# A change to a kernel

A Trainium2 kernel in raw Bass. Each change is traced through the code before it is run; then its result is given, and at the end why.

## The inputs

From the reference program:

~~~python
kernel_name = 'mk_decoder_postln_d2_seqx_r8_f0a696'
~~~

The reference program's inputs, by name, type and shape:

~~~text
x: float32 [2, 256, 256]
ctx_2048: float32 [2, 512, 256]
mask_BxS2_bk0: bool [2, 512]
L0_attn_W_qkv: float32 [768, 256]
L0_attn_W_out: float32 [256, 256]
L0_ffn_gate_w: float32 [8, 256]
L0_ffn_W: float32 [256, 256]
L0_ffn_atoms: float32 [64, 2048]
L0_ffn_expert_atom_weights: float32 [8, 64]
L0_ffn_importance: float32 [8, 2048]
L0_ffn_mask_idx: int32 [2048]
L1_attn_Wq: float32 [256, 256]
L1_attn_Wk: float32 [256, 256]
L1_attn_Wv: float32 [256, 256]
L1_attn_Wo: float32 [256, 256]
L1_xattn_Wq: float32 [256, 256]
L1_xattn_bq: float32 [256]
L1_xattn_Wkv: float32 [256, 512]
L1_xattn_bkv: float32 [512]
L1_xattn_Wp: float32 [256, 256]
L1_xattn_bp: float32 [256]
L1_ffn_w_gate: float32 [256, 64]
L1_ffn_w_shared_up: float32 [256, 128]
L1_ffn_w_shared_down: float32 [64, 256]
L1_ffn_w_up: float32 [64, 256, 64]
L1_ffn_w_down: float32 [64, 32, 256]
~~~

## The kernel

This version passes the check below. Parts that the changes do not touch are left out, as marked.

~~~python
import math
from contextlib import ExitStack
import numpy as np
import concourse.bass as bass
from concourse import mybir
from concourse.alu_op_type import AluOpType as ALU
ACT = mybir.ActivationFunctionType
AX = mybir.AxisListType
F32 = mybir.dt.float32
BF16 = mybir.dt.bfloat16
I32 = mybir.dt.int32
I16 = mybir.dt.int16
U32 = mybir.dt.uint32
U8 = mybir.dt.uint8
P = 128
B, S, D = 2, 256, 256
N = B * S
TT = N // P
DC = D // P
M = 512
MT = M // P
KT = B * MT
EPS_LN = 1e-5
EPS_LIN = 1e-9
E0, NA, NS = 8, 64, 2048
SJ = NS // P
# ... lines 27 to 38 left out
STAGES = 6
# ... lines 40 to 44 left out
def build(nc, t, out):
    with ExitStack() as ctx:
        def sb(name, shape, dt=F32):
            return ctx.enter_context(nc.sbuf_tensor(name, shape, dt))
        sems = {}
        def sem(name):
            if name not in sems:
                sems[name] = ctx.enter_context(nc.semaphore(name))
            return sems[name]
        ps = ctx.enter_context(nc.psum_tensor("ps", [P, 8 * 512], F32))
        def bank(k, n=1):
            return ps[:, 512 * k:512 * (k + n)]
        x_tok = [sb("x_even", [P, TT, D]), sb("x_odd", [P, TT, D])]
        xT = [sb("xT_even", [P, DC, N]), sb("xT_odd", [P, DC, N])]
        res = sb("res", [P, TT, D])
        stats = sb("stats", [P, TT, 6])
        meanvar = sb("meanvar", [P, TT, 2])
# ... lines 62 to 68 stand in the diff
        mask_u8 = sb("mask_u8", [P, B, M], U8)
        mask_add = sb("mask_add", [P, B, M])
        valid = sb("valid", [P, B])
        w_ffn0 = sb("w_ffn0", [P, DC, D])
        w_router0 = sb("w_router0", [P, DC, E0])
        wq1 = sb("wq1", [P, DC, D])
        wk1 = sb("wk1", [P, DC, D])
        wv1 = sb("wv1", [P, DC, D])
        wo1 = sb("wo1", [P, DC, D])
# ... lines 78 to 84 left out
        w_router1 = sb("w_router1", [P, DC, E1])
        w_su = sb("w_su", [P, DC, 2 * HS])
        w_sd = sb("w_sd", [HS, D])
        ident = sb("ident", [P, P])
        ident_b = sb("ident_b", [P, P], BF16)
        tri_b = sb("tri_b", [P, P], BF16)
        ones_b = sb("ones_b", [P, P], BF16)
        keep_state = sb("keep_state", [P, N])
        iota_row = sb("iota_row", [P, D])
# ... lines 94 to 99 stand in the diff
        head_rows = sb("head_rows", [H1, D])
        small = sb("small", [P, 2048])
        area = {"a": sb("area_a", [P, 12288]), "b": sb("area_b", [P, 14336])}
        taken = {"small": 0}
        area["small"] = small
        def carve(where, at, shape, dt=F32, rows=P):
            words = math.prod(shape) * mybir.dt.size(dt) // 4
            assert at + words <= area[where].shape[1], (where, at, shape)
            v = area[where][0:rows, at:at + words]
            if dt != F32:
                v = v.bitcast(dt)
            if len(shape) == 2:
                v = v.rearrange("p (a b) -> p a b", a=shape[0])
            if len(shape) == 3:
                v = v.rearrange("p (a b c) -> p a b c", a=shape[0], b=shape[1])
            return v
        def tiny(shape, dt=F32):
# ... lines 117 to 124 stand in the diff
        k_sum = carve("a", 7 * N, [N])
        phi_q = carve("a", 8 * N, [N])
        den = carve("a", 9 * N, [N])
        num = carve("a", 10 * N, [N])
        lin = carve("a", 11 * N, [DC, N])
        s2 = carve("a", 8 * N, [TT, M])
        p2 = carve("a", 0, [TT, M])
        pT2 = carve("a", 4 * M, [TT, MT, P])
        mx2, nb2, z2, rz2 = tiny([TT]), tiny([TT]), tiny([TT]), tiny([TT])
# ... lines 134 to 139 stand in the diff
        weighted = carve("b", 4 * NS + SJ * D, [NS], rows=E0)
        idx_col = sb("idx_col", [P, SJ], I32)
        row_id = tiny([SJ])
        mix = tiny([NA])[0:E0]
        mix_z = tiny([3])[0:E0]
        mixT = tiny([E0])[0:NA]
        vals = carve("a", 0, [2, N])
        prod = carve("a", 2 * N, [2, N])
# ... lines 148 to 162 left out
        kx = carve("a", 17 * N, [KT, D])
# ... lines 164 to 171 left out
        ivh = carve("b", 14 * N, [KT * HX, PAIR], BF16)
# ... lines 173 to 178 left out
        kam, ksc, krs = tiny([KT, HX]), tiny([KT, HX]), tiny([KT, HX])
# ... lines 180 to 184 left out
        pTx = carve("a", DC * E1 * 2 * HE + 3 * B * M, [2, KT * P], BF16)
# ... lines 186 to 203 left out
        def proj(i):
            return bank(6 + i // 2)[:, D * (i % 2):D * (i % 2) + D]
# ... lines 206 to 220 left out
            count = [0]
            def link(ins):
                count[0] += 1
                ins.then_inc(sem(name), 1)
                eng.wait_ge(sem(name), count[0])
            return link
        @block.sync
        def _(sp):
# ... lines 229 to 248 stand in the diff
            load("wq1", wq1[:], t["wq1"].rearrange(two, p=P), of="stage4")
            load("wk1", wk1[:], t["wk1"].rearrange(two, p=P), of="stage4")
            load("wv1", wv1[:], t["wv1"].rearrange(two, p=P), of="stage4")
            load("wo1", wo1[:], t["wo1"].rearrange(two, p=P), of="stage4")
            load("wqx", wqx[:], t["wqx"].rearrange(two, p=P), of="stage5")
            load("wpx", wpx[:], t["wpx"].rearrange(two, p=P), of="stage5")
            load("bqx", bqx[:], t["bqx"], of="stage5")
            load("bpx", bpx[:], t["bpx"], of="stage5")
            load("w_router1", w_router1[:], t["w_router1"].rearrange(two, p=P), of="stage6")
            load("w_su", w_su[:], t["w_su"].rearrange(two, p=P), of="stage6")
            load("w_sd", w_sd[:], t["w_sd"], of="stage6")
            if STAGES >= 6:
                sp.wait_ge(sem("qTx_ps"), HX // 2)
                load("w_up", w_up.rearrange("p c k h -> p (c k h)"), t["w_up"])
                sp.wait_ge(sem("px_ready"), TT * HX)
                sp.wait_ge(sem("ox_ps"), TT * HX)
                load("w_down", w_down, t["w_down"].rearrange("(g p) d -> p g d", p=P))
            for i in range(TT):
                sp.wait_ge(sem(f"x_ready{STAGES}"), i + 1)
                sp.dma_start(out[i * P:(i + 1) * P, :], x_tok[STAGES % 2][:, i, :]).then_inc(sem("out_done"), 16)
            sp.wait_ge(sem("out_done"), 16 * TT)
        @block.gpsimd
        def _(pool):
            link = linker(pool, "pool_chain")
            def select(buf, pattern, base, mult, op, fill):
                return pool.affine_select(out=buf, in_=buf, compare_op=op, fill=fill, base=base,
                                          pattern=pattern, channel_multiplier=mult)
            pool.iota(part_id[:], [[P, DC]], base=0, channel_multiplier=1, allow_small_or_imprecise_dtypes=True)
# ... lines 277 to 281 left out
            link(pool.iota(iota_row[:], [[1, D]], base=0, channel_multiplier=0, allow_small_or_imprecise_dtypes=True))
            pool.sem_inc(sem("first_const_ready"), 1)
# ... lines 284 to 306 left out
            pool.sem_inc(sem("const_ready"), 1)
            def linear_numerator(c):
                pool.wait_ge(sem("sums_ready"), c + 1)
                if c:
                    pool.wait_ge(sem("lin_ready"), c)
                pool.tensor_tensor(out=num, in0=phi_q, in1=kv_sum, op=ALU.mult).then_inc(sem("num_ready"), 1)
            def inverse_deviation(n, i):
                pool.wait_ge(sem("var_ready"), nth(n, i))
# ... lines 315 to 324 stand in the diff
                s = k % 2
                pool.wait_ge(sem("kr_ready"), k + 1)
                z = ks[:, s, :].rearrange("p (h d) -> p h d", h=HX)
                r = kr[:, s, :].rearrange("p (h d) -> p h d", h=HX)
                rest = kres[:, s, :].rearrange("p (h d) -> p h d", h=HX)
                part = kstack[:, s, :].rearrange("p (h w) -> p h w", h=HX)
                scale = ksc[:, k, :].unsqueeze(2).broadcast_to([P, HX, DHX])
                pool.tensor_tensor(out=z, in0=r, in1=scale, op=ALU.mult).then_inc(sem("ks_ready"), 1)
                pool.wait_ge(sem("ks_ready"), k + 1)
                if k >= 2:
                    pool.wait_ge(sem("kTx_ps"), k - 1)
                link(pool.tensor_copy(part[:, :, 0:DHX], z))
                link(pool.tensor_tensor(out=rest, in0=z, in1=part[:, :, 0:DHX], op=ALU.subtract))
                link(pool.tensor_copy(part[:, :, DHX:2 * DHX], rest))
# ... lines 339 to 344 stand in the diff
                    for k in range(KT):
                        stack_keys(k)
                if n == 5:
                    pool.wait_ge(sem("x_ready4"), TT)
                    pool.memset(qTx, 0.0).then_inc(sem("qTx_cleared"), 1)
                    pool.wait_ge(sem("in_stage5"), 4 * 16)
                    pool.wait_ge(sem("xT_ps"), nth(4, TT - 1))
                    pool.tensor_tensor(out=x_tok[0][:], in0=x_tok[0][:], in1=bpx[:].unsqueeze(1).broadcast_to([P, TT, D]),
                                       op=ALU.add).then_inc(sem("bias_added"), 1)
                    for u in range(TT * HX):
                        pool.wait_ge(sem("maxx_ready"), u + 1)
                        pool.tensor_scalar(nbx[:, u:u + 1], mxx[:, u:u + 1], -1.0, math.log(255.0),
                                           ALU.mult, ALU.add).then_inc(sem("biasx_ready"), 1)
                        if u > HX and u % HX == NORM_AT - 1:
                            inverse_deviation(5, u // HX - 1)
                for i in range(TT - 1 if n == 5 else 0, TT):
                    inverse_deviation(n, i)
                if n == 3 and STAGES > 3:
                    pool.wait_ge(sem("x_ready3"), TT)
                    pool.memset(v1, 0.0).then_inc(sem("v1_cleared"), 1)
                    pool.memset(ivh, 0.0).then_inc(sem("ivh_cleared"), 1)
# ... lines 366 to 382 stand in the diff
            for v in range(DC * B):
                c, half = divmod(v, B)
                act.wait_ge(sem("vTx_ps"), v + 1)
                act.activation(vTx[:, c, half * M:(half + 1) * M], bank(6 + v % 2), ACT.Identity,
                               bias=bvx[:, c:c + 1]).then_inc(sem("vTx_ready"), 1)
# ... lines 388 to 393 stand in the diff
                    slot = bank(4 + i % 2)[:, 0:D].rearrange("p (c t) -> p c t", c=DC)
                    act.activation(xT[n % 2][:, :, i * P:(i + 1) * P], slot, ACT.Copy).then_inc(sem(f"xT_ready{n}"), 1)
            def stage2():
                for i in range(TT):
                    act.wait_ge(sem("nb2_ready"), i + 1)
                    act.activation(p2[:, i, :], s2[:, i, :], ACT.Exp, bias=nb2[:, i:i + 1], scale=1.0 / 16,
                                   accum_out=z2[:, i:i + 1]).then_inc(sem("p2_ready"), 1)
                    if i:
# ... lines 402 to 406 left out
            def stage3():
                act.wait_ge(sem("xT_ready2"), TT)
                act.activation(x_parts[0], xT[0][:], ACT.Copy).then_inc(sem("x_high_ready"), 1)
                act.wait_ge(sem("gap0_ready"), 1)
                act.activation(exp0, gap0, ACT.Exp).then_inc(sem("exp0_ready"), 1)
                act.wait_ge(sem("gate0T_ps"), 1)
                act.activation(gate0T, bank(0)[0:E0, :], ACT.Copy).then_inc(sem("gate0T_ready"), 1)
                for j in range(SJ + 2):
                    if j < SJ:
# ... lines 416 to 424 left out
            def stage4():
# ... lines 426 to 431 left out
                for u in range(TT * H1 // HU):
# ... lines 433 to 437 left out
                    for j in range(HU):
                        a = act.activation(unit_p1(u)[:, j, 0:nk, :], s1[u % 2][:, j, 0:nk * P].rearrange("p (b k) -> p b k", b=nk),
                                           ACT.Exp, bias=nmx1[:, u % 2, j:j + 1], scale=-1.0,
                                           accum_out=z1[:, i, HU * g + j:HU * g + j + 1])
                    a.then_inc(sem("p1_ready"), 1)
            def stage5():
# ... lines 444 to 450 left out
                for u in range(TT * HX):
# ... lines 452 to 455 left out
                    act.activation(px[:, u % PX, :], sx[:, u % 3, :], ACT.Exp, bias=nbx[:, u:u + 1],
# ... lines 457 to 483 left out
            def stage6():
                act.wait_ge(sem("score1_ps"), 1)
                act.activation(score1.rearrange("p i e -> p (i e)"), bank(7)[:, 0:TT * E1], ACT.Sigmoid).then_inc(sem("score1_ready"), 1)
# ... lines 487 to 500 left out
            for n in range(1, STAGES + 1):
                if n > 1:
                    unit[n]()
                if n < STAGES:
                    to_xT(n)
        @block.tensor
        def _(pe):
            def dense(dst, lhsT, rhs, start=True, stop=True, **kw):
                for c in range(DC):
# ... lines 510 to 521 stand in the diff
            pe.wait_ge(sem("in_ctxT"), 16)
            pe.wait_ge(sem("in_keys"), 3 * 16)
            for v in range(DC * B):
                c, half = divmod(v, B)
                if v == 1:
                    pe.wait_ge(sem("mixT_ready"), 1)
                if v >= 2:
                    pe.wait_ge(sem("vTx_ready"), v - 1)
                dense(bank(6 + v % 2), lambda d: wkvx[:, d, D + c * P:D + (c + 1) * P],
                      lambda d: ctxT[:, d, half * M:(half + 1) * M]).then_inc(sem("vTx_ps"), 1)
            pe.wait_ge(sem("exp_ready"), 1)
            pe.wait_ge(sem("phi_ready"), 1)
            def keys(k):
                if k >= 2:
                    pe.wait_ge(sem("kx_out"), k - 1)
                dense(bank(k % 2)[:, 0:D], lambda d: ctxT[:, d, k * P:(k + 1) * P], lambda d: wkvx[:, d, 0:D]).then_inc(sem("kx_ps"), 1)
# ... lines 538 to 554 stand in the diff
                    if i >= 2:
                        pe.wait_ge(sem(f"xT_ready{n}"), i - 1)
                    for c in range(DC):
                        mm = pe.transpose(bank(4 + i % 2)[:, c * P:(c + 1) * P], x_tok[n % 2][:, i, c * P:(c + 1) * P], ident[:])
                    mm.then_inc(sem("xT_ps"), 1)
# ... lines 560 to 569 stand in the diff
                pe.wait_ge(sem("xT_ready1"), TT)
                for i in range(TT + 1):
                    if i < TT:
                        pe.wait_ge(sem("p2_ready"), i + 1)
                        if i >= 2:
                            pe.wait_ge(sem("pT2_ready"), i - 1)
                        for k in range(MT):
                            mm = pe.transpose(bank(4 + i % 2)[:, k * P:(k + 1) * P], p2[:, i, k * P:(k + 1) * P], ident[:])
                        mm.then_inc(sem("pT2_ps"), 1)
                    if i < NS // 512:
                        mix_atoms(i)
                    if i:
                        b = (i - 1) // (TT // B)
                        pe.wait_ge(sem("pT2_ready"), i)
                        for k in range(MT):
                            mm = pe.matmul(proj(i - 1), pT2[:, i - 1, k, :], ctx_tok[:, b * MT + k, :],
                                           start=k == 0, stop=k == MT - 1)
                        mm.then_inc(sem("proj2"), 1)
            def stage3():
# ... lines 589 to 591 left out
                for i in range(TT):
                    pe.wait_ge(sem("xT_ready2"), i + 1)
                    mm = dense(bank(0)[:, E0 * i:E0 * (i + 1)], tile_of(2, i), lambda c: w_router0[:, c, :])
                mm.then_inc(sem("logit0_ps"), 1)
                for i in range(TT):
                    dense(proj(i), tile_of(2, i), lambda c: w_ffn0[:, c, :], start=i % 2 == 0, stop=False,
                          skip_group_check=True)
                def gather(j):
                    if j >= 2:
                        pe.wait_ge(sem("prod_ready"), j - 1)
                    for c in range(DC):
                        for k, part in enumerate(x_parts):
                            pe.matmul(bank(2 if j % 2 else 1), col_hot[:, c, j:NS:SJ], part[:, c, :],
                                      start=c == 0 and k == 0, stop=c == DC - 1 and k == 2)
                def values(j):
                    if j >= 2:
                        pe.wait_ge(sem("vals_ready"), j - 1)
                    pe.matmul(bank(3 + j % 2 * 2), weighted[:, j:NS:SJ], gate0T, start=True, stop=True).then_inc(sem("vals_ps"), 1)
                def turn_keys(k):
                    pe.wait_ge(sem("kstack_ready"), k + 1)
                    if k:
                        pe.wait_ge(sem("kTx_ready"), k)
                    for c in range(HX // 2):
                        mm = pe.transpose(bank(4).bitcast(BF16)[:, c * P:(c + 1) * P], kstack[:, k % 2, c * P:(c + 1) * P], ident_b[:])
# ... lines 616 to 622 stand in the diff
                mm.then_inc(sem("gate0T_ps"), 1)
                pe.wait_ge(sem("x_parts_ready"), 1)
                gather(0)
                pe.wait_ge(sem("gate0T_ready"), 1)
                values(0)
                gather(1)
                values(1)
                for j in range(SJ):
                    pe.wait_ge(sem("prod_ready"), j + 1)
                    for i in range(TT):
                        mm = pe.matmul(proj(i), prod[:, j % 2, i * P:(i + 1) * P], row_hot[:, j, :],
                                       start=False, stop=j == SJ - 1, skip_group_check=True)
                        if j == SJ - 1:
                            mm.then_inc(sem("proj3"), 1)
                    if j < SJ - 1:
                        mm.then_inc(sem("prod_used"), 1)
                    if j + 2 < SJ:
# ... lines 640 to 643 left out
            def stage4():
                pe.wait_ge(sem("in_stage4"), 4 * 16)
                pe.wait_ge(sem("xT_ready3"), TT)
                for c in range(DC):
                    for k, w in ((0, wq1), (1, wk1)):
                        dense(bank(2 * c + k), lambda d: w[:, d, c * P:(c + 1) * P], lambda d: xT[1][:, d, :]).then_inc(sem("qk1_ps"), 1)
                for i in range(TT):
                    dense(bank(4 + i // 2)[:, D * (i % 2):D * (i % 2) + D], tile_of(3, i), lambda d: wv1[:, d, :]).then_inc(sem("v1_ps"), 1)
                for c in range(DC):
                    for k in range(KT):
# ... lines 654 to 704 left out
                def project(i):
                    pe.wait_ge(sem("att1_ready"), i + 1)
                    dense(bank(7)[:, 0:D], lambda c: attT1[:, i % 2, c, :], lambda c: wo1[:, c, :]).then_inc(sem("proj4"), 1)
# ... lines 708 to 729 left out
            def stage5():
                pe.wait_ge(sem("in_stage5"), 4 * 16)
                pe.wait_ge(sem("xT_ready4"), TT)
                for i in range(TT):
                    dense(bank(i // 2)[:, D * (i % 2):D * (i % 2) + D], tile_of(4, i), lambda d: wqx[:, d, :]).then_inc(sem("qx_ps"), 1)
# ... lines 735 to 746 left out
                pe.wait_ge(sem("kTx_ready"), KT)
# ... lines 748 to 757 left out
                def turn(u):
# ... lines 759 to 761 left out
                    for k in range(KT):
# ... lines 763 to 765 left out
                def apply(u):
# ... lines 767 to 770 left out
                    for k in range(KT):
                        mm = pe.matmul(dst, ivh[:, k * HX + h, :], pTx[:, u % 2, k * P:(k + 1) * P],
                                       start=h % 2 == 0 and k == 0, stop=h % 2 == 1 and k == KT - 1)
# ... lines 774 to 784 left out
                def project(i):
                    pe.wait_ge(sem("attx_ready"), i + 1)
                    dense(bank(6 + i % 2)[:, 0:D], lambda c: attTx[:, i % 2, c, :], lambda c: wpx[:, c, :]).then_inc(sem("proj5"), 1)
# ... lines 788 to 808 left out
            def stage6():
                pe.wait_ge(sem("in_stage6"), 3 * 16)
                for i in range(TT):
                    pe.wait_ge(sem("xT_ready5"), i + 1)
                    mm = dense(bank(7)[:, E1 * i:E1 * (i + 1)], tile_of(5, i), lambda c: w_router1[:, c, :])
                mm.then_inc(sem("score1_ps"), 1)
                def up(g):
                    if g >= 2:
                        pe.wait_ge(sem("hidden_ready"), g - 1)
                    xs = lambda c: xT[1][:, c, :]
                    rows = slice(P * g, P * (g + 1))
                    dense(bank(g % 2), lambda c: w_up[:, c, 0, rows], xs)
                    dense(bank(2 + g % 2), lambda c: w_up[:, c, 1, rows], xs).then_inc(sem("up_ps"), 1)
# ... lines 822 to 838 left out
                def down(g):
                    pe.wait_ge(sem("hidden_ready"), g + 1)
                    for i in range(TT):
                        mm = pe.matmul(proj(i), hidden[:, g % 2, i * P:(i + 1) * P], w_down[:, g, :],
                                       start=g == 0 and i % 2 == 0, stop=g == NG - 1, skip_group_check=True)
# ... lines 844 to 848 left out
                dense(bank(5), lambda c: w_su[:, c, :], lambda c: xT[1][:, c, :]).then_inc(sem("shared_ps"), 1)
# ... lines 850 to 858 left out
                for i in range(TT):
                    pe.matmul(proj(i), shared[:, i * P:(i + 1) * P], w_sd[:], start=False, stop=False, skip_group_check=True)
                down(1)
                for g in range(2, NG):
                    if g + 1 < NG:
                        up(g + 1)
                        spread_gates(g + 1)
                    down(g)
            unit = [None, None, stage2, stage3, stage4, stage5, stage6]
# ... lines 868 to 874 stand in the diff
            link = linker(dve, "dve_chain")
# ... lines 876 to 892 stand in the diff
                link(dve.tensor_reduce(valid[:], mask_add[:], AX.X, ALU.max))
                link(TS(mask_add[:], mask_add[:], -1.0, -16 * MASKED, ALU.add, ALU.mult))
            def weigh_entries():
                dve.wait_ge(sem("imp_ready"), 1)
                for k in range(NS // 512):
# ... lines 898 to 922 stand in the diff
            def norm_scale(n, i):
                dve.wait_ge(sem("rstd_ready"), nth(n, i))
                TS(x_tok[n % 2][:, i, :], res[:, i, :], meanvar[:, i, 0:1], rstd[:, i:i + 1],
                   ALU.subtract, ALU.mult).then_inc(sem(f"x_ready{n}"), 1)
            def norm(n, residual):
                for i in range(TT):
                    residual(i)
                    norm_stats(n, i)
# ... lines 931 to 933 left out
            def projected(n, i):
                dve.wait_ge(sem(f"proj{n}"), 2 * (i // 2) + 2)
            def residual1(i):
                projected(1, i)
                dve.wait_ge(sem("in_x"), 16)
                link(STT(out=res[:, i, :], in0=proj(i), scalar=16 ** -0.5, in1=x_tok[0][:, i, :], op0=ALU.mult, op1=ALU.add))
            def stage2():
                for i in range(TT):
                    dve.wait_ge(sem("s2_ps"), i + 1)
# ... lines 943 to 948 stand in the diff
                    link(TS(rz2[:, i:i + 1], rz2[:, i:i + 1], valid[:, i // (TT // B):i // (TT // B) + 1], None, ALU.mult))
            def residual2(i):
                projected(2, i)
                link(STT(out=res[:, i, :], in0=proj(i), scalar=rz2[:, i:i + 1], in1=x_tok[1][:, i, :], op0=ALU.mult, op1=ALU.add))
            def residual(n):
                def add(i):
                    projected(n, i)
                    link(TTN(out=res[:, i, :], in0=proj(i), in1=x_tok[(n - 1) % 2][:, i, :], op=ALU.add))
                return add
            def stage3():
                weigh_entries()
                dve.wait_ge(sem("logit0_ps"), 1)
                link(TS(logit0.rearrange("p i e -> p (i e)"), bank(0)[:, 0:TT * E0], -50.0, 50.0, ALU.max, ALU.min))
# ... lines 962 to 969 left out
                ids = iota_row[:, 0:E0].unsqueeze(1).broadcast_to([P, TT, E0])
                for k, hot_k in ((0, hot0), (1, hot1)):
                    link(TTN(out=hot_k, in0=idx0f[:, :, k:k + 1].broadcast_to([P, TT, E0]), in1=ids, op=ALU.is_equal))
                dve.wait_ge(sem("exp0_ready"), 1)
                link(TS(w10, exp0, 1.0, None, ALU.add))
                link(dve.reciprocal(w10, w10))
                link(TTN(out=w20, in0=w10, in1=exp0, op=ALU.mult))
                for hot_k, w in ((hot0, w10), (hot1, w20)):
                    link(TTN(out=hot_k, in0=hot_k, in1=w.unsqueeze(2).broadcast_to([P, TT, E0]), op=ALU.mult))
                TTN(out=gate0, in0=hot0, in1=hot1, op=ALU.add).then_inc(sem("gate0_ready"), 1)
                dve.wait_ge(sem("x_high_ready"), 1)
                link(TTN(out=x_rest, in0=xT[0][:], in1=x_parts[0], op=ALU.subtract))
                link(dve.tensor_copy(x_parts[1], x_rest))
                TTN(out=x_parts[2], in0=x_rest, in1=x_parts[1], op=ALU.subtract).then_inc(sem("x_parts_ready"), 1)
                def quantise(am, sc, rs):
                    link(TS(sc, am, 1.0 / 127, 1e-8, ALU.mult, ALU.max))
                    link(dve.reciprocal(rs, sc))
                def quantise_keys(k):
                    z = kx[:, k, :]
                    heads = z.rearrange("p (h d) -> p h d", h=HX)
                    dve.wait_ge(sem("kx_out"), k + 1)
                    link(TTN(out=z, in0=z, in1=bkx[:], op=ALU.add))
# ... lines 992 to 996 left out
                    link(TTN(out=r.rearrange("p (h d) -> p h d", h=HX), in0=heads,
                             in1=krs[:, k, :].unsqueeze(2).broadcast_to([P, HX, DHX]), op=ALU.mult))
                    link(TS(r, r, ROUND, ROUND, ALU.add, ALU.subtract))
                    TS(r, r, 127.0, -127.0, ALU.min, ALU.max).then_inc(sem("kr_ready"), 1)
                def quantise_values(c):
# ... lines 1002 to 1004 left out
                    link(TS(vr, vTx[:, c, :], vrs[:, c:c + 1], ROUND, ALU.mult, ALU.add))
                    link(TS(vr, vr, ROUND, 127.0, ALU.subtract, ALU.min))
                    link(TS(ivT[:, c, :], vr, -127.0, None, ALU.max))
                quantise_keys(0)
                for j in range(SJ):
# ... lines 1010 to 1012 left out
                    TTN(out=prod[:, j % 2, :], in0=bank(2 if j % 2 else 1), in1=vals[:, j % 2, :],
                        op=ALU.mult).then_inc(sem("prod_ready"), 1)
                    if j % 2 == 0 and j // 2 + 1 < KT:
# ... lines 1016 to 1018 left out
            def stage4():
                dve.wait_ge(sem("const_ready"), 1)
                link(dve.tensor_reduce(head_sel[:], head_of[:].rearrange("p g j -> p j g"), AX.X, ALU.add))
                dve.sem_inc(sem("head_sel_ready"), 1)
                link(dve.tensor_reduce(unit_sel[:], head_of[:], AX.X, ALU.add))
                link(TS(unit_sel[:], unit_sel[:], DH1 ** -0.5, None, ALU.mult))
                for c in range(DC):
                    dve.wait_ge(sem("qk1_ps"), 2 * c + 1)
                    for g in range(UC):
                        q = TS(qT1[:, c * UC + g, :], bank(2 * c), unit_sel[:, g:g + 1], None, ALU.mult)
# ... lines 1029 to 1038 left out
                def maxima(u):
# ... lines 1040 to 1043 left out
                    for j in range(HU):
                        m = dve.tensor_tensor_reduce(s1[u % 2][:, j, 0:nk * P].rearrange("p (b k) -> p b k", b=nk),
                                                     unit_s1(u)[:, 0:nk, j, :], window[:, 2 - nk:2, :], -1.0, -LOWEST,
                                                     ALU.add, ALU.min, nmx1[:, u % 2, j:j + 1])
# ... lines 1048 to 1055 left out
                def invert_z(i):
                    dve.wait_ge(sem("p1_ready"), H1 // HU * (i + 1))
                    dve.reciprocal(rz1[:, i, :], z1[:, i, :]).then_inc(sem("rz1_ready"), 1)
# ... lines 1059 to 1064 left out
                def normalise(i):
# ... lines 1066 to 1068 left out
                    TTN(out=a, in0=bank(7)[:, P:P + D], in1=a, op=ALU.mult).then_inc(sem("att1_ready"), 1)
                def add(i):
                    dve.wait_ge(sem("proj4"), i + 1)
                    TTN(out=res[:, i, :], in0=bank(7)[:, 0:D], in1=x_tok[1][:, i, :], op=ALU.add).then_inc(sem("res4_ready"), 1)
# ... lines 1073 to 1079 left out
                for c in range(DC):
                    dve.wait_ge(sem("iv_ps"), c + 1)
                    src = bank(6 + c).bitcast(BF16).rearrange("p (k g j d) -> p k g j d", k=KT, j=2, d=DHX)
                    dst = ivh.rearrange("p (k c g j) (l d) -> p k c g j l d", k=KT, c=DC, j=2, l=2)
# ... lines 1084 to 1086 left out
                for u in range(units):
# ... lines 1088 to 1099 left out
                    if i >= 0 and u % per == 5:
                        add(i)
# ... lines 1102 to 1108 left out
                add(TT - 1)
                norm_stats(4, TT - 1)
                norm_scale(4, TT - 1)
            def stage5():
                dve.wait_ge(sem("in_stage5"), 4 * 16)
                for i in range(0, TT, 2):
                    dve.wait_ge(sem("qx_ps"), i + 2)
                    TTN(out=qx[:, i:i + 2, :], in0=bank(i // 2).rearrange("p (i d) -> p i d", i=2),
                        in1=bqx[:].unsqueeze(1).broadcast_to([P, 2, D]), op=ALU.add).then_inc(sem("qx_ready"), 1)
# ... lines 1118 to 1123 left out
                link(TS(qsc_, qam_, scale / 127, 1e-8, ALU.mult, ALU.max))
                link(dve.reciprocal(qrs_, qsc_))
                link(TTN(out=heads, in0=heads, in1=qrs_.unsqueeze(2).broadcast_to([P, TT * HX, DHX]), op=ALU.mult))
                link(TS(flat, flat, scale, ROUND, ALU.mult, ALU.add))
                TS(flat, flat, ROUND, 127.0, ALU.subtract, ALU.min).then_inc(sem("q_rounded"), 1)
                dve.wait_ge(sem("q_rounded"), 1)
                stack = qstack.rearrange("p i (h w) -> p (i h) w", w=KW)
                for k in range(3):
                    q = TS(stack[:, :, k * DHX:(k + 1) * DHX], heads, -127.0, None, ALU.max)
# ... lines 1133 to 1137 left out
                def maximum(u):
# ... lines 1139 to 1141 left out
                    dve.tensor_tensor_reduce(sx[:, u % 3, :], bank(2 * (u % 2), 2), zero[:].broadcast_to([P, B * M]),
                                             qsc[:, u // HX, u % HX:u % HX + 1], LOWEST, ALU.add, ALU.max,
# ... lines 1144 to 1149 left out
                def invert_z(i):
                    dve.wait_ge(sem("px_ready"), HX * (i + 1))
                    dve.reciprocal(rzx[:, i, :], zx[:, i, :]).then_inc(sem("rzx_ready"), 1)
                def normalise(i):
                    dve.wait_ge(sem("zfx_ps"), i + 1)
                    a = attTx[:, i % 2].rearrange("p c q -> p (c q)")
                    TTN(out=a, in0=bank(6 + i % 2)[:, D:2 * D], in1=a, op=ALU.mult).then_inc(sem("attx_ready"), 1)
                def add(i):
                    dve.wait_ge(sem("proj5"), i + 1)
                    dve.wait_ge(sem("bias_added"), 1)
                    TTN(out=res[:, i, :], in0=bank(6 + i % 2)[:, 0:D], in1=x_tok[0][:, i, :], op=ALU.add).then_inc(sem("res5_ready"), 1)
# ... lines 1161 to 1164 left out
                for u in range(units):
# ... lines 1166 to 1169 left out
                    if u >= HX:
# ... lines 1171 to 1175 left out
                        if u % HX == 8:
                            add(i)
# ... lines 1178 to 1182 left out
                add(TT - 1)
                norm_stats(5, TT - 1)
                norm_scale(5, TT - 1)
            def stage6():
                dve.wait_ge(sem("score1_ready"), 1)
                ids = iota_row[:, 0:E1].unsqueeze(1).broadcast_to([P, TOPK, E1])
# ... lines 1189 to 1195 left out
                link(dve.tensor_reduce(sum1, top1[:, :, 0:TOPK], AX.X, ALU.add))
                link(dve.reciprocal(rsum1, sum1))
                for i in range(TT):
                    link(TTN(out=hot, in0=idx1f[:, i, 0:TOPK].unsqueeze(2).broadcast_to([P, TOPK, E1]), in1=ids, op=ALU.is_equal))
                    link(dve.tensor_reduce(picked[:, i, :], hot.rearrange("p k e -> p e k"), AX.X, ALU.add))
                    dve.tensor_copy(picked_b[:, i, :], picked[:, i, :]).then_inc(sem("picked_ready"), 1)
                link(TTN(out=gate1, in0=picked, in1=score1, op=ALU.mult))
                link(TTN(out=gate1, in0=gate1, in1=rsum1.unsqueeze(2).broadcast_to([P, TT, E1]), op=ALU.mult))
                dve.wait_ge(sem("count_ps"), 1)
                flat = gate1.rearrange("p i e -> p (i e)")
                STT(out=flat, in0=bank(6)[:, 0:TT * E1], scalar=float(CAP), in1=flat, op0=ALU.is_le, op1=ALU.mult).then_inc(sem("gate1_ready"), 1)
# ... lines 1207 to 1212 left out
                for g in range(NG):
                    s = g % 2
                    dve.wait_ge(sem("silu_ready"), g + 1)
                    link(TTN(out=gated[:, s, :], in0=bank(2 + s), in1=silu[:, s, :], op=ALU.mult))
# ... lines 1217 to 1219 left out
                    TTN(out=hidden[:, s, :], in0=bank(4 + s), in1=gated[:, s, :], op=ALU.mult).then_inc(sem("hidden_ready"), 1)
                    if g == 0:
                        dve.wait_ge(sem("silu_shared_ready"), 1)
                        TTN(out=shared, in0=bank(5)[0:HS, :], in1=silu_shared, op=ALU.mult).then_inc(sem("shared_ready"), 1)
            work = [None, None, stage2, stage3, stage4, stage5, stage6]
            adds = [None, residual1, residual2, residual(3), None, None, residual(6)]
            for n in range(1, STAGES + 1):
                if n > 1:
                    work[n]()
                if adds[n]:
                    norm(n, adds[n])
def _layout(a):
    def rows(v, shape):
        return np.broadcast_to(v, (P,) + shape)
# ... lines 1234 to 1241 stand in the diff
        "idx": idx, "idx_row": rows(idx, (NS,)),
        "wq1": a["L1_attn_Wq"].T, "wk1": a["L1_attn_Wk"].T, "wv1": a["L1_attn_Wv"].T, "wo1": a["L1_attn_Wo"].T,
        "wqx": a["L1_xattn_Wq"], "wkvx": a["L1_xattn_Wkv"], "wpx": a["L1_xattn_Wp"],
        "bqx": rows(a["L1_xattn_bq"], (D,)), "bkx": rows(a["L1_xattn_bkv"][0:D], (D,)),
        "bvx": a["L1_xattn_bkv"][D:2 * D].reshape(DC, P).T, "bpx": rows(a["L1_xattn_bp"], (D,)),
        "w_router1": a["L1_ffn_w_gate"], "w_su": a["L1_ffn_w_shared_up"], "w_sd": a["L1_ffn_w_shared_down"],
        "w_up": a["L1_ffn_w_up"].reshape(E1, DC, P, 2, HE).transpose(2, 1, 3, 0, 4).reshape(P, -1), "w_down": a["L1_ffn_w_down"].reshape(E1 * HE, D),
    }
def kernel(**inputs):
# ... lines 1251 to 1263 left out
    return r.results[0]["out_0_dram"].reshape(B, S, D)
~~~

## The check

Each version is built for the chip and then run in the instruction-level simulator with its race detector on. The run must end, and the outputs must be finite and agree with the reference within bounds. A version can fail by a data race, a semaphore race, a deadlock, NaN or inf, wrong values, a read of memory that it has not written, or a refusal by the build. The simulator fills memory that was never written with NaN and refuses most reads of bytes that still belong to an earlier tile.

## Change 1, to the kernel above

~~~diff
--- before.py
+++ after.py
@@ -62,7 +62,7 @@
         var_eps = sb("var_eps", [P, TT])
         rstd = sb("rstd", [P, TT])
         minus_half = sb("minus_half", [P, TT])
-        w_qkv0 = sb("w_qkv0", [P, DC, 3 * D])
+        w_qkv0 = [sb("w_qkv0_low", [P, DC, 3, P]), sb("w_qkv0_high", [P, DC, 3, P])]
         w_out0 = sb("w_out0", [P, DC, D])
         ctxT = sb("ctxT", [P, DC, B * M])
         ctx_tok = sb("ctx_tok", [P, KT, D])
@@ -94,6 +94,7 @@
         part_id = sb("part_id", [P, DC])
         window = sb("window", [P, 2, P])
         zero = sb("zero", [P, 1])
+        settled = sb("settled", [P, 1])
         head_of = sb("head_of", [P, UC, HU])
         head_sel = sb("head_sel", [P, HU])
         unit_sel = sb("unit_sel", [P, UC])
@@ -117,8 +118,8 @@
             v = carve("small", taken["small"], shape, dt)
             taken["small"] += (math.prod(shape) * mybir.dt.size(dt) + 3) // 4
             return v
-        exp_kq = carve("a", 0, [2, N])
-        relu_kq = carve("a", 2 * N, [2, N])
+        exp_kq = [carve("a", 0, [2, N]), carve("b", 16 * N, [2, N])]
+        relu_kq = [carve("a", 2 * N, [2, N]), carve("b", 18 * N, [2, N])]
         phi_k = carve("a", 4 * N, [N])
         kv = carve("a", 5 * N, [N])
         kv_sum = carve("a", 6 * N, [N])
@@ -134,6 +135,7 @@
         atoms = carve("b", 0, [NS], rows=NA)
         idx_row = carve("b", NS, [NS], I32)
         col_hot = carve("b", 2 * NS, [DC, NS], BF16)
+        col_id = carve("b", 3 * NS, [NS], BF16)
         x_parts = [carve("b", 3 * NS + k * DC * N // 2, [DC, N], BF16) for k in range(3)]
         x_rest = carve("a", 10 * N, [DC, N])
         row_hot = carve("b", 4 * NS, [SJ, D])
@@ -229,20 +231,21 @@
             def load(name, dst, src, of=None):
                 sp.dma_start(dst, src).then_inc(sem("in_" + (of or name)), 16)
             two = "(c p) n -> p c n"
-            load("xT", xT[0][:], t["xT"].rearrange(two, p=P))
-            load("w_qkv0", w_qkv0[:], t["w_qkv0"].rearrange(two, p=P))
+            load("xT", xT[0][:].rearrange("p c n -> p (c n)"), t["xT"])
+            for c in range(DC):
+                load(f"w_qkv0_{c}", w_qkv0[c][:].rearrange("p d m n -> p (d m n)"), t[f"w_qkv0_{c}"])
             load("mix", mix, t["mix"])
-            load("imp", weighted, t["imp"])
+            load("mask", mask_u8[:], t["mask"])
             load("idx_col", idx_col[:], t["idx"].rearrange("(p j) -> p j", j=SJ))
-            load("idx_row", idx_row, t["idx_row"])
-            load("mask", mask_u8[:], t["mask"])
             load("ctxT", ctxT[:], t["ctxT"].rearrange(two, p=P))
             load("wkvx", wkvx[:], t["wkvx"].rearrange(two, p=P), of="keys")
             load("bkx", bkx[:], t["bkx"], of="keys")
             load("bvx", bvx[:], t["bvx"], of="keys")
-            load("atoms", atoms, t["atoms"])
             load("x", x_tok[0][:], t["x"].rearrange("(i p) d -> p i d", p=P))
             load("w_out0", w_out0[:], t["w_out0"].rearrange(two, p=P))
+            load("imp", weighted, t["imp"])
+            load("idx_row", idx_row, t["idx_row"])
+            load("atoms", atoms, t["atoms"])
             load("ctx", ctx_tok[:], t["ctx"].rearrange("(k p) d -> p k d", p=P))
             load("w_router0", w_router0[:], t["w_router0"].rearrange(two, p=P))
             load("w_ffn0", w_ffn0[:], t["w_ffn0"].rearrange(two, p=P))
@@ -315,10 +318,11 @@
                 link(pool.tensor_scalar(var_eps[:, i:i + 1], meanvar[:, i, 1:2], EPS_LN, None, ALU.add))
                 pool.tensor_tensor(out=rstd[:, i:i + 1], in0=var_eps[:, i:i + 1], in1=minus_half[:, i:i + 1],
                                    op=ALU.pow).then_inc(sem("rstd_ready"), 1)
-            pool.wait_ge(sem("row_id_ready"), 1)
             for c in range(DC):
                 linear_numerator(c)
-                for j in range(c * SJ // DC, (c + 1) * SJ // DC):
+            def rows_of_entries():
+                pool.wait_ge(sem("row_id_ready"), 1)
+                for j in range(SJ):
                     o = pool.tensor_scalar(row_hot[:, j, :], iota_row[:], row_id[:, j:j + 1], None, ALU.is_equal)
                 o.then_inc(sem("row_hot_ready"), 1)
             def stack_keys(k):
@@ -339,6 +343,8 @@
                 pool.tensor_tensor(out=part[:, :, 2 * DHX:3 * DHX], in0=rest, in1=part[:, :, DHX:2 * DHX],
                                    op=ALU.subtract).then_inc(sem("kstack_ready"), 1)
             for n in range(1, STAGES + 1):
+                if n == 2:
+                    rows_of_entries()
                 if n == 3:
                     pool.wait_ge(sem("x_ready2"), TT)
                     link(pool.memset(kstack, 0.0))
@@ -366,17 +372,13 @@
         @block.scalar
         def _(act):
             link = linker(act, "act_chain")
-            act.wait_ge(sem("in_imp"), 16)
-            act.activation(weighted, weighted, ACT.Sigmoid).then_inc(sem("imp_ready"), 1)
             act.wait_ge(sem("mixmax_ready"), 1)
             act.activation(mix, mix, ACT.Exp, bias=mix_z[:, 0:1], accum_out=mix_z[:, 1:2]).then_inc(sem("mixexp_ready"), 1)
             for c in range(DC):
-                act.wait_ge(sem("qkv_ps"), c + 1)
-                if c:
-                    act.wait_ge(sem("phi_ready"), c)
-                for m, b in ((0, 3 * c), (1, 3 * c + 2)):
-                    act.activation(exp_kq[:, m, :], bank(b), ACT.Exp)
-                    act.activation(relu_kq[:, m, :], bank(b), ACT.Relu).then_inc(sem("exp_ready"), 1)
+                for m, b in ((0, 0), (1, 2)):
+                    act.wait_ge(sem("qkv_ps"), 3 * c + b + 1)
+                    act.activation(exp_kq[c][:, m, :], bank(3 * c + b), ACT.Exp)
+                    act.activation(relu_kq[c][:, m, :], bank(3 * c + b), ACT.Relu).then_inc(sem("exp_ready"), 1)
             act.wait_ge(sem("mixT_ps"), 1)
             act.activation(mixT, bank(7)[0:NA, 0:E0], ACT.Copy).then_inc(sem("mixT_ready"), 1)
             act.wait_ge(sem("in_keys"), 3 * 16)
@@ -388,6 +390,10 @@
             for k in range(KT):
                 act.wait_ge(sem("kx_ps"), k + 1)
                 act.activation(kx[:, k, :], bank(k % 2)[:, 0:D], ACT.Copy).then_inc(sem("kx_out"), 1)
+            act.wait_ge(sem("in_imp"), 16)
+            act.activation(weighted, weighted, ACT.Sigmoid).then_inc(sem("imp_ready"), 1)
+            act.wait_ge(sem("first_const_ready"), 1)
+            act.activation(settled[:], iota_row[:, 0:1], ACT.Exp)
             def to_xT(n):
                 for i in range(TT):
                     act.wait_ge(sem("xT_ps"), nth(n, i))
@@ -510,12 +516,10 @@
                     mm = pe.matmul(dst, lhsT(c), rhs(c), start=start and c == 0, stop=stop and c == DC - 1, **kw)
                 return mm
             pe.wait_ge(sem("in_xT"), 16)
-            pe.wait_ge(sem("in_w_qkv0"), 16)
             for c in range(DC):
+                pe.wait_ge(sem(f"in_w_qkv0_{c}"), 16)
                 for k, m in enumerate((1, 2, 0)):
-                    mm = dense(bank(3 * c + k), lambda d: w_qkv0[:, d, D * m + P * c:D * m + P * (c + 1)],
-                               lambda d: xT[0][:, d, :])
-                mm.then_inc(sem("qkv_ps"), 1)
+                    dense(bank(3 * c + k), lambda d: w_qkv0[c][:, d, m, :], lambda d: xT[0][:, d, :]).then_inc(sem("qkv_ps"), 1)
             pe.wait_ge(sem("first_const_ready"), 1)
             pe.wait_ge(sem("mix_ready"), 1)
             pe.transpose(bank(7)[0:NA, 0:E0], mix, ident[0:E0, 0:E0]).then_inc(sem("mixT_ps"), 1)
@@ -538,17 +542,21 @@
             for k in range(KT):
                 keys(k)
             pe.wait_ge(sem("vTx_ready"), DC * B)
-            pe.wait_ge(sem("lin_ready"), DC)
             pe.wait_ge(sem("in_w_out0"), 16)
-            for i in range(TT):
-                dense(proj(i), lambda c: lin[:, c, i * P:(i + 1) * P], lambda c: w_out0[:, c, :]).then_inc(sem("proj1"), 1)
+            for c in range(DC):
+                pe.wait_ge(sem("lin_ready"), c + 1)
+                for i in range(TT):
+                    mm = pe.matmul(proj(i), lin[:, c, i * P:(i + 1) * P], w_out0[:, c, :], start=c == 0 and i % 2 == 0,
+                                   stop=c == DC - 1, skip_group_check=True)
+                    if c == DC - 1:
+                        mm.then_inc(sem("proj1"), 1)
             def mix_atoms(k):
                 pe.wait_ge(sem("in_atoms"), 16)
                 pe.wait_ge(sem("nb2_ready"), k + 1)
                 pe.matmul(bank(k)[0:E0, :], mixT, atoms[:, 512 * k:512 * (k + 1)],
                           start=True, stop=True).then_inc(sem("delta_ps"), 1)
-            def transpose_x(n):
-                for i in range(TT):
+            def transpose_x(n, tiles=range(TT)):
+                for i in tiles:
                     pe.wait_ge(sem(f"x_ready{n}"), i + 1)
                     if n == 3 and i == 0:
                         pe.wait_ge(sem("kTx_ready"), KT)
@@ -560,10 +568,12 @@
             def tile_of(n, i):
                 return lambda c: xT[n % 2][:, c, i * P:(i + 1) * P]
             def stage2():
-                pe.wait_ge(sem("in_ctxT"), 16)
+                pe.wait_ge(sem("kx_out"), KT)
+                transpose_x(1, [0, 1])
                 for i in range(TT):
                     b = i // (TT // B)
-                    pe.wait_ge(sem("kx_out"), KT)
+                    if 1 <= i < TT - 1:
+                        transpose_x(1, [i + 1])
                     pe.wait_ge(sem("xT_ready1"), i + 1)
                     dense(bank(i), tile_of(1, i), lambda c: ctxT[:, c, b * M:(b + 1) * M]).then_inc(sem("s2_ps"), 1)
                 pe.wait_ge(sem("in_ctx"), 16)
@@ -616,7 +626,7 @@
                     mm.then_inc(sem("kTx_ps"), 1)
                 pe.wait_ge(sem("col_hot_ready"), DC)
                 pe.wait_ge(sem("weighted_ready"), NS // 512)
-                pe.wait_ge(sem("row_hot_ready"), DC)
+                pe.wait_ge(sem("row_hot_ready"), 1)
                 pe.wait_ge(sem("gate0_ready"), 1)
                 for i in range(TT):
                     mm = pe.transpose(bank(0)[0:E0, i * P:(i + 1) * P], gate0[:, i, :], ident[:])
@@ -868,7 +878,7 @@
             for n in range(1, STAGES + 1):
                 if n > 1:
                     unit[n]()
-                if n < STAGES:
+                if 1 < n < STAGES:
                     transpose_x(n)
         @block.vector
         def _(dve):
@@ -876,17 +886,19 @@
             TS, TTN, STT = dve.tensor_scalar, dve.tensor_tensor, dve.scalar_tensor_tensor
             dve.wait_ge(sem("in_mix"), 16)
             dve.tensor_reduce(mix_z[:, 0:1], mix, AX.X, ALU.max, negate=True).then_inc(sem("mixmax_ready"), 1)
+            dve.wait_ge(sem("mixexp_ready"), 1)
+            link(dve.reciprocal(mix_z[:, 2:3], mix_z[:, 1:2]))
+            TS(mix, mix, mix_z[:, 2:3], None, ALU.mult).then_inc(sem("mix_ready"), 1)
             dve.wait_ge(sem("in_idx_col"), 16)
             link(TS(idx_col[:], idx_col[:], D.bit_length() - 1, None, ALU.logical_shift_right))
             dve.tensor_copy(row_id, idx_col[:]).then_inc(sem("row_id_ready"), 1)
-            dve.wait_ge(sem("mixexp_ready"), 1)
-            link(dve.reciprocal(mix_z[:, 2:3], mix_z[:, 1:2]))
-            TS(mix, mix, mix_z[:, 2:3], None, ALU.mult).then_inc(sem("mix_ready"), 1)
-            dve.wait_ge(sem("first_const_ready"), 1)
-            dve.wait_ge(sem("in_idx_row"), 16)
-            link(TS(idx_row, idx_row, D - 1, None, ALU.bitwise_and))
-            for c in range(DC):
-                TS(col_hot[:, c, :], idx_row, part_id[:, c:c + 1], None, ALU.is_equal).then_inc(sem("col_hot_ready"), 1)
+            def columns_of_entries():
+                dve.wait_ge(sem("first_const_ready"), 1)
+                dve.wait_ge(sem("in_idx_row"), 16)
+                link(TS(idx_row, idx_row, D - 1, None, ALU.bitwise_and))
+                link(dve.tensor_copy(col_id, idx_row))
+                for c in range(DC):
+                    TS(col_hot[:, c, :], col_id, part_id[:, c:c + 1], None, ALU.is_equal).then_inc(sem("col_hot_ready"), 1)
             def mask_rows():
                 dve.wait_ge(sem("in_mask"), 16)
                 link(TS(mask_add[:], mask_u8[:], 1.0, None, ALU.min))
@@ -898,25 +910,26 @@
                     dve.wait_ge(sem("delta_ps"), k + 1)
                     w = weighted[:, 512 * k:512 * (k + 1)]
                     TTN(out=w, in0=bank(k)[0:E0, :], in1=w, op=ALU.mult).then_inc(sem("weighted_ready"), 1)
+            mask_rows()
             for c in range(DC):
                 dve.wait_ge(sem("exp_ready"), 2 * c + 1)
-                link(STT(out=phi_k, in0=exp_kq[:, 0, :], scalar=1.0, in1=relu_kq[:, 0, :], op0=ALU.min, op1=ALU.add))
+                link(STT(out=phi_k, in0=exp_kq[c][:, 0, :], scalar=1.0, in1=relu_kq[c][:, 0, :], op0=ALU.min, op1=ALU.add))
+                dve.wait_ge(sem("qkv_ps"), 3 * c + 2)
                 link(TTN(out=kv, in0=phi_k, in1=bank(3 * c + 1), op=ALU.mult))
                 if c:
                     dve.wait_ge(sem("num_ready"), c)
                 dve.tensor_tensor_scan(kv_sum, keep_state[:], kv, 0.0, ALU.mult, ALU.add)
                 link(dve.tensor_tensor_scan(k_sum, keep_state[:], phi_k, 0.0, ALU.mult, ALU.add))
                 dve.wait_ge(sem("exp_ready"), 2 * c + 2)
-                STT(out=phi_q, in0=exp_kq[:, 1, :], scalar=1.0, in1=relu_kq[:, 1, :], op0=ALU.min,
+                STT(out=phi_q, in0=exp_kq[c][:, 1, :], scalar=1.0, in1=relu_kq[c][:, 1, :], op0=ALU.min,
                     op1=ALU.add).then_inc(sem("phi_ready"), 1)
                 dve.wait_ge(sem("phi_ready"), c + 1)
-                dve.sem_inc(sem("sums_ready"), 1)
                 link(TTN(out=den, in0=phi_q, in1=k_sum, op=ALU.mult))
-                link(TS(den, den, EPS_LIN, None, ALU.add))
+                TS(den, den, EPS_LIN, None, ALU.add).then_inc(sem("sums_ready"), 1)
+                dve.wait_ge(sem("sums_ready"), c + 1)
                 link(dve.reciprocal(den, den))
                 dve.wait_ge(sem("num_ready"), c + 1)
                 TTN(out=lin[:, c, :], in0=num, in1=den, op=ALU.mult).then_inc(sem("lin_ready"), 1)
-            mask_rows()
             def norm_stats(n, i):
                 link(dve.bn_stats(stats[:, i, :], res[:, i, :]))
                 dve.bn_aggr(meanvar[:, i, :], stats[:, i, :]).then_inc(sem("var_ready"), 1)
@@ -943,6 +956,7 @@
                     link(dve.tensor_tensor_reduce(s2[:, i, :], bank(i), mask_add[:, i // (TT // B), :], 1.0, LOWEST,
                                                   ALU.add, ALU.max, mx2[:, i:i + 1]))
                     TS(nb2[:, i:i + 1], mx2[:, i:i + 1], -1.0 / 16, None, ALU.mult).then_inc(sem("nb2_ready"), 1)
+                columns_of_entries()
                 for i in range(TT):
                     dve.wait_ge(sem("p2_ready"), i + 1)
                     link(dve.reciprocal(rz2[:, i:i + 1], z2[:, i:i + 1]))
@@ -1234,8 +1248,10 @@
     x = a["x"].reshape(N, D)
     ctx = a["ctx_2048"].reshape(B * M, D)
     idx = a["L0_ffn_mask_idx"]
+    w_qkv0 = a["L0_attn_W_qkv"].reshape(3, DC, P, DC, P).transpose(1, 4, 3, 0, 2).reshape(DC, P, -1)
     return {
-        "x": x, "xT": x.T, "w_qkv0": a["L0_attn_W_qkv"].T, "w_out0": a["L0_attn_W_out"].T,
+        "x": x, "xT": x.T.reshape(DC, P, N).transpose(1, 0, 2).reshape(P, -1), "w_qkv0_0": w_qkv0[0], "w_qkv0_1": w_qkv0[1],
+        "w_out0": a["L0_attn_W_out"].T,
         "ctx": ctx, "ctxT": ctx.T, "mask": rows(a["mask_BxS2_bk0"], (B, M)),
         "w_router0": a["L0_ffn_gate_w"].T, "w_ffn0": a["L0_ffn_W"].T, "atoms": a["L0_ffn_atoms"],
         "mix": a["L0_ffn_expert_atom_weights"], "imp": a["L0_ffn_importance"],
~~~

### Trace

1. Hunks in order.
- `w_qkv0` becomes two tiles `[P, DC, 3, P]`; `settled` `[P, 1]` is new.
- `exp_kq`, `relu_kq` become lists; the second members lie in area b at 16N and 18N. `col_id` is new in area b at 3*NS.
- Loads: `xT` and weights are pre-laid out; `mask` moves earlier; `imp`, `idx_row`, `atoms` move later.
- Pool: `row_hot` fill moves to n == 2, with one increment of `row_hot_ready`.
- Act: the sigmoid of `weighted` moves after the `kx` copies; waits are per bank; an Exp into `settled` is added.
- PE: `qkv_ps` counts 6; `proj1` runs c-outer; the `transpose_x(1)` transposes move into stage2; the `row_hot_ready` wait is 1.
- DVE: the mix chain moves earlier; the `first_const_ready` wait and the `col_hot` build move into stage2; `mask_rows` moves ahead of the linear loop; `sums_ready` rides on an instruction.
- `_layout`: new arrays for `xT` and the weights.

2. Weight layout. `reshape(3, DC, P, DC, P).transpose(1, 4, 3, 0, 2)` gives (c, p, d, m, n). The tile is read as `w_qkv0[c][:, d, m, :]`, matching the old column `D*m + P*c + n` and row `d*P + p`. `xT` becomes (p, c, n), matching `"p c n -> p (c n)"`. The values are unchanged. The code that declares DRAM tensors is left out.

3. Area b, in words (N = 512, NS = 2048). `exp_kq[1]` is 8192..9216 and `relu_kq[1]` 9216..10240. `row_hot` is 8192..12288, so it overlaps both. Could Pool overwrite them early? `rows_of_entries()` follows `inverse_deviation(1, i)` for all i, hence `var_ready` from DVE's norm 1, which follows every read of those tiles. That closes it. `col_id` is 6144..7168 over `x_parts` (6144..7680). Act writes `x_parts[0]` after `xT_ready2`, which descends from `x_ready2`, after DVE's `columns_of_entries()`. The `weighted` tile starts at 12288 and `idx_row` ends at 4096, so no load lands on the new tiles. Some other carves are left out.

4. `qkv_ps` counts. c = 0 gives 1, 2, 3 on banks 0, 1, 2; c = 1 gives 4, 5, 6 on banks 3, 4, 5. Act waits `3*c + b + 1`: 1 and 3, then 4 and 6. DVE reads bank `3c+1` after `3*c + 2`: 2, then 5. Each count matches its bank. `exp_ready` reaches 1..4, against DVE waits of 1, 2, 3, 4.

5. Keys into banks 0 and 1: PE waits `exp_ready` 1 (Act has read bank 0) and `phi_ready` 1, which follows the linked `kv` read of bank 1. Closed.

6. `proj1` in c-outer form. For c = 0, i = 0 has start and clears bank 6; i = 1 has start False and finds clear bits in columns 256..511, so it overwrites. The Trainium skill's PSUM page states exactly this: `first_mm` on the first matmul of the bank only, with disjoint columns. Tile i = 2 does the same for bank 7. For c = 1 all four accumulate, and `proj1` reaches 4. DVE waits 2 for tiles 0 and 1, when PE is on bank 7. `lin[:, 0]` is read while DVE writes `lin[:, 1]`: disjoint bytes.

7. Transposes in stage2. Tiles 0 and 1 go first to banks 4 and 5. Loop i = 1 transposes tile 2 after `xT_ready1` 1; i = 2 transposes tile 3 after `xT_ready1` 2; i = 3 transposes none. All four come once, in Act's order. DVE's norm 1 needs only `proj1` and `rstd_ready`, so no cycle forms. The removed `in_ctxT` wait is covered by the one PE makes before the `vTx` loop. The p2 transposes reuse banks 4 and 5 after `xT_ready1` TT.

8. `sums_ready` now comes from the `den` add. Pool reads `phi_q` and `kv_sum`, both before it in DVE order and behind linked or waited instructions. The c = 1 overwrite of `kv_sum` waits `num_ready` 1. Closed.

9. The removed DVE wait. Before the change, `dve.wait_ge(sem("first_const_ready"), 1)` stood ahead of the linear loop. Now it is inside `columns_of_entries()`, called in stage2. Which constants does DVE read in between? `dve.tensor_tensor_scan(kv_sum, keep_state[:], kv, ...)` reads `keep_state`, as does the `k_sum` scan.
Who writes `keep_state`? The full load list has none. DVE's printed prologue and Act's printed prologue do not write it. What remains is Pool's constants section, partly left out at 277 to 281 and 284 to 306. The old DVE stream waited on no Pool constant other than `first_const_ready` before the scan, which places the write before that increment.

10. Is there another path from Pool to the c = 0 scan? DVE's waits up to there are `in_mix`, `mixexp_ready`, `in_idx_col`, `in_mask`, `exp_ready` 1 and `qkv_ps` 2, plus its own chain.
- `mixexp_ready`: Act, after `mixmax_ready` from DVE. No Pool.
- `exp_ready` 1: Act, after `qkv_ps` 1.
- `qkv_ps`: PE, after `in_xT` and `in_w_qkv0_0`. PE's `pe.wait_ge(sem("first_const_ready"), 1)` comes after all six qkv groups.
- The loads come from SP with no Pool wait printed ahead of them.
- `if c: dve.wait_ge(sem("num_ready"), c)` is skipped at c = 0; the first `num_ready` wait comes after both scans.
So nothing orders Pool's write of `keep_state` with DVE's first scan. The engines run independently and synchronise only through semaphores, as the Trainium skill's architecture overview says. Pool may well finish sooner in time, but no semaphore establishes it.

11. Remaining places. Act's `settled` Exp waits `first_const_ready` before reading `iota_row`. In stage2 `columns_of_entries()` has its own wait for `part_id`; values 0..255 are exact in bf16. `imp_ready` is met before DVE's `weigh_entries`. `row_hot_ready` 1 matches its single increment, and `mix_ready` precedes PE's mix transpose.

12. Weighing. The one fault found is the unordered read of `keep_state` by the c = 0 scan against Pool's setup write. It is unordered on every schedule and comes early in the kernel. The residual doubt is that the writing line is left out, so its engine is inferred by elimination. The forecast is a data race on `keep_state`.

Verdict before the run: it fails with a data race (chance of passing: 14 in 100).

### Result

The version failed with a data race.

~~~text
RaceCondition: Single-core race (core 0)
READ(keep_state) without proper synchronization with prior op WRITE(keep_state) which is Pool instruction #8, but this READ is only synchronized with Pool instructions through #4.
Prior Instruction I-99 :  PL Memset out=[dt.float32@keep_state_set:[[512, 128], [1, 512]]] mode=Const constant=1065353216 
Current Instruction I-4166 : DVE TensorScalarPtr wait:S[dve_chain]>=7 out=[dt.float32@area_a_set+3072:[[12288, 128], [1, 512]]] in=[dt.float32@keep_state_set:[[512, 128], [1, 512]], 0, dt.float32@area_a_set+2560:[[12288, 128], [1, 512]]] op0=AluOpType.mult reverse0=False op1=AluOpType.add reverse1=False apply_transpose=False is_tensor_scalar_addr=False is_scalar_tensor_tensor=True is_tensor_tensor_scan=True negate_second_output=False 
~~~

## Trying a fix

Steps 9 and 10 found this fault: the READ, I-4166, is DVE's c = 0 `kv_sum` scan; the WRITE, I-99, is Pool instruction #8, the `keep_state` Memset, while the read is synchronised through #4 only. DVE needs the moved `first_const_ready` wait before the loop.

~~~diff
--- before.py
+++ after.py
@@ -912,4 +912,5 @@
                     TTN(out=w, in0=bank(k)[0:E0, :], in1=w, op=ALU.mult).then_inc(sem("weighted_ready"), 1)
             mask_rows()
+            dve.wait_ge(sem("first_const_ready"), 1)
             for c in range(DC):
                 dve.wait_ge(sem("exp_ready"), 2 * c + 1)
~~~

The wait orders both `keep_state` scans after Pool's first constants, likely including every write of that tile, since the passing kernel had only this wait ahead of them. The count of 1 is the one that PE already uses, and Pool's printed increment needs nothing from the linear loop. The main risk is a second race hidden behind the first, likely in a left-out carve over 16N to 20N of area b. A pass is more likely than not. Chance of passing: 83 in 100.

The patched version passed the check.

The run confirms the cure: the added wait orders both scans after Pool's write of `keep_state` (the patched version was not run on a chip). The try guessed, marked likely, that left-out Pool lines put every such write before the increment. Its claim that the increment needs nothing from the linear loop also rests on left-out lines, 277 to 281; the patched run ended, which agrees with it. "had only this wait ahead of them" is false: `in_idx_row` and others preceded the scans too. `phi_k` and `kv` at c = 0 lose their overlap with Pool's first constants; a wait directly before the first scan would spare them.

## Why change 1 failed

The rule is from the message and from the Trainium skill's architecture overview: engines synchronise only through semaphores, and unsynchronised access is a real hazard. Before the change, `dve.wait_ge(sem("first_const_ready"), 1)` in the DVE prologue stood ahead of both scans and ordered them after the constants. A chip could read unset `keep_state` if Pool ran late; not run.

The trace in hindsight. The forecast before the run was right. Steps 9 and 10 decided it.

Step 7 has one false phrase: "DVE's norm 1 needs only `proj1` and `rstd_ready`". `residual1` also has `dve.wait_ge(sem("in_x"), 16)`. That is an SP load, so the no-cycle finding stands.

Step 9 inferred the writer's engine from left-out lines by elimination. The message settles that doubt: it is Pool. The patched version shows that the `first_const_ready` wait orders the write before the scans.

To carry over. When a semaphore wait moves later on an engine's queue, list every read and write between its old and new place, including reads of constants such as `keep_state` that the moved block never names. For each, find another semaphore path back to the other engine's access that it must follow, checking the first trip where an `if c:` wait is skipped.
